# A change to a kernel

A Trainium2 kernel in raw Bass. Each change is traced through the code before it is run; then its result is given, and at the end why.

## The inputs

The reference program's inputs, by name, type and shape:

~~~text
L0_attn_x: float32 [32, 256, 128]
L0_attn_Wqkv: float32 [128, 384]
L0_attn_bqkv: float32 [384]
L0_attn_W1p: float32 [128, 64]
L0_attn_W2p: float32 [128, 64]
L0_attn_plucker_scale: float32 [16]
L0_attn_Wout: float32 [128, 128]
L0_attn_bout: float32 [128]
L0_ffn_weight_q: int8 [128, 128]
L0_ffn_weight_scale: float32 [128]
L0_ffn_bias: float32 [128]
L1_attn_Wc_down: float32 [128, 64]
L1_attn_Wq_up: float32 [64, 128]
L1_attn_Wkv_up: float32 [64, 16]
L1_attn_Wc_proj: float32 [128, 128]
L1_ffn_wqkv: float32 [2, 128, 1536]
L1_ffn_q_scale: float32 [2, 64]
L1_ffn_k_scale: float32 [2, 64]
L1_ffn_wo: float32 [2, 512, 128]
L1_ffn_ln_g: float32 [2, 128]
L1_ffn_ln_b: float32 [2, 128]
L1_ffn_w1: float32 [2, 128, 682]
L1_ffn_b1: float32 [2, 682]
L1_ffn_w2: float32 [2, 341, 128]
L1_ffn_b2: float32 [2, 128]
~~~

## The kernel

This version passes the check below. Parts that the changes do not touch are left out, as marked.

~~~python
from contextlib import ExitStack
import concourse.bass as bass
from concourse import mybir
P = 128
T = 256
NT = T // P
D = 128
H = 16
DH = D // H
R = 4
G = H // R
W = P // R
QC = 64
NC = T // QC
DEPTH = 4
QDEPTH = 6
LAG = 2
SEGS = 4
LATEST = 8
ONE = DH + 6
HW = DH + 1
NL = 6
HL = H * NL
WH = 8
WD = 64
INNER = WH * WD
WIN = 64
NW = T // WIN
HP = WH // 2
HID = 341
HCH = [(0, 128), (128, 128), (256, HID - 256)]
LN_EPS = 1e-5
Q_EPS = 1e-6
LINE_EPS2 = 1e-24
ROUND = 12582912.0
ALU = mybir.AluOpType
ACT = mybir.ActivationFunctionType
AX = mybir.AxisListType.X
# ... lines 39 to 41 left out
def build(nc, ins, out, NB, phases=("A", "B", "C0", "D0", "C1", "D1"), debug=None):
    ctx = ExitStack()
    with ctx:
        def sb(name, shape, dt=F32):
            return ctx.enter_context(nc.sbuf_tensor(name, shape, dt))
        NCONST = 19
        NSETUP = 7
        SECOND = NB + 1
# ... lines 50 to 56 left out
        def S(name):
            name = goes_on.get(name, (name,))[0]
            if name not in sems:
                sems[name] = ctx.enter_context(nc.semaphore(name))
            return sems[name]
        def at(name, count):
            return count + goes_on.get(name, (name, 0))[1] * NB
        def seen(count):
            return not isinstance(count, int) or count > 0
        def carry(eng):
            eng.sem_inc(S("carried"), 1)
        def scratch(name):
            return nc.dram_tensor(name, (NB * T, D), F32, kind="Internal").ap()
# ... lines 70 to 72 left out
        def tile_of(dram, b):
            return dram[bass.ds(b * T, T), :].rearrange("(t p) d -> p t d", p=P)
        nat = ctx.enter_context(nc.psum_tensor("nat", [P, 4, 512], F32))
        t_ps = ctx.enter_context(nc.psum_tensor("t_ps", [P, 2, 512], F32))
        bank6, bank7 = (ctx.enter_context(nc.psum_tensor(f"bank{k}", [P, 512], F32)) for k in (6, 7))
        bank4, bank5 = t_ps[:, 0], t_ps[:, 1]
        query_ps, key_ps = nat, t_ps
        ident = sb("ident", [P, P])
        ident_bf = sb("ident_bf", [P, P], BF16)
        tri_T = sb("tri_T", [P, W])
        tri = sb("tri", [P, 2, 2, QC], BF16)
        one_row = sb("one_row", [P, 1])
        neg_half = sb("neg_half", [P, 64])
# ... lines 86 to 132 left out
        lrn = sb("lrn", [P, NT * H])
        qT = sb("qT", [P, QDEPTH, G, T])
        kT = sb("kT", [P, QDEPTH, G, T])
        v_blk = sb("v_blk", [P, QDEPTH, NC, R, 2, W])
        negmax = sb("negmax", [P, R, 2, NC])
        negmax_T = sb("negmax_T", [P, W])
        pT = sb("pT", [P, 2, 2 * R * QC * (1 + 2 + 3 + 4)])
        part = sb("part", [P, 2 * T])
        inv = sb("inv", [P, NT * 2 * R, 2])
# ... lines 142 to 190 left out
        def bc(ap, n):
            return ap.unsqueeze(len(ap.shape)).broadcast_to(list(ap.shape) + [n])
        def pipeline(eng, step):
            def on(i):
                return tuple(0 <= i + s < NB for s in (1, 0, -1, -2))
            for i in range(-1, NB + 2):
                step(i, i % 2, on(i))
        def causal_pipeline(eng, parts):
            for g in range(-1, SECOND + NB + LATEST):
                for seg in range(SEGS):
                    for layer, part in enumerate(parts):
                        i = g - SECOND * layer
                        if i >= -1:
                            part(i, seg, lambda s: 0 <= i - s < NB,
                                 lambda s: -LAG * layer <= i - s < NB - LAG * (1 - layer))
        def key_chunk(jc):
            return T - QC * jc, 2 * R * (T * jc - QC * jc * (jc - 1) // 2)
        def query_unit(u):
            return NC - 1 - u // 2, u % 2
        def key_unit(u):
            return NC - 1 - query_unit(u)[0], 1 - u % 2
        def layer_of(n):
            return n // NB
        QUERY_AHEAD, KEY_AHEAD = 1, 0
        def query_bank(r):
            return query_ps[:, r]
        def key_bank(r):
            return key_ps[:, r % 2]
        def sp_causal(sp, layer):
            base = layer * NB
            def load(i, n, m):
                if layer == 1:
                    sp.wait_ge(S("stored"), 16 * (i + 1))
                    carry(sp)
                if seen(n - 3):
                    sp.wait_ge(S("xn"), n - 3)
                    carry(sp)
                if seen(n):
                    sp.wait_ge(S("xl"), 16 * n)
                    carry(sp)
                sp.dma_start(xt[:, m], tile_of(x_in if layer == 0 else x1_d, i)).then_inc(S("xl"), 16)
            def load_again(i, n, m):
                if seen(n - 3):
                    sp.wait_ge(S("res_a" if layer == 0 else "added"), n - 3)
                    carry(sp)
                if seen(n):
                    sp.wait_ge(S("xr"), 16 * n)
                    carry(sp)
                sp.dma_start(xr[:, m], tile_of(x_in if layer == 0 else x1_d, i)).then_inc(S("xr"), 16)
            def maxima_in(n, m):
                sp.wait_ge(S("ntr"), n + 1)
                carry(sp)
                for j in range(2):
                    for half in range(2):
                        rows = QC * j + W * half
                        to = qT[ONE:P:W, n % QDEPTH, 2 * j:2 * j + 2].rearrange("p k (c h w) -> p (k c) h w", c=NC, h=2)
                        sp.dma_start(to[:, :, half], negmax_T[rows:rows + W]).then_inc(S("neg"), 16)
            def xn_out(i, n, m):
                sp.wait_ge(S("xn"), n + 1)
                carry(sp)
                if seen(i):
                    sp.wait_ge(S("xn_stored"), 16 * i)
                    carry(sp)
                sp.dma_start(tile_of(xn_d, i), xn[:, m]).then_inc(S("xn_stored"), 16)
            def store(i, n, m):
                sp.wait_ge(S("added"), n + 1)
                carry(sp)
                if seen(n):
                    sp.wait_ge(S("stored"), 16 * n)
                    carry(sp)
                sp.dma_start(tile_of(x1_d if layer_of(n) == 0 else x2_d, n % NB), res[:, m]).then_inc(S("stored"), 16)
            def step(i, seg, on, late):
                def at_stage(s):
                    return i - s, base + i - s, (base + i - s) % DEPTH
                if (layer, seg) == (0, 0):
                    if on(4):
                        maxima_in(*at_stage(4)[1:])
                elif (layer, seg) == (0, 1):
                    if on(4):
                        load_again(*at_stage(4))
                elif (layer, seg) == (0, 2):
                    if on(-1):
                        load(*at_stage(-1))
                    if late(6):
                        store(*at_stage(6))
                elif (layer, seg) == (1, 0):
                    if on(5):
                        load_again(*at_stage(5))
                elif (layer, seg) == (1, 1):
                    if on(3):
                        maxima_in(*at_stage(3)[1:])
                elif (layer, seg) == (1, 2):
                    if on(-1):
                        load(*at_stage(-1))
                    if late(5):
                        store(*at_stage(5))
                elif (layer, seg) == (1, 3):
                    if on(0):
                        xn_out(*at_stage(0))
            return step
        x_in = ins["x"]
        def natural(dram, b):
            return dram[bass.ds(b * T, T), :].rearrange("(t p) d -> p t d", p=P)
        def load_shifted(sp, src, i, par, name):
            half = D // 2
            sp.dma_start(hs[:, par, :, 0:half], natural(src, i)[:, :, 0:half]).then_inc(S(name), 16)
            sp.dma_start(hs[1:P, par, 0, half:D], src[bass.ds(i * T, P - 1), half:D]).then_inc(S(name), 16)
            sp.dma_start(hs[:, par, 1, half:D], src[bass.ds(i * T + P - 1, P), half:D]).then_inc(S(name), 16)
# ... lines 299 to 369 left out
        def _(sp):
# ... lines 371 to 386 left out
            for layer in range(2):
                if f"C{layer}" not in phases:
                    continue
                if layer == 1:
# ... lines 391 to 401 left out
                sp.wait_ge(S("c_stored"), 16 * NB * (layer + 1))
                if f"D{layer}" not in phases:
                    continue
                pipeline(sp, sp_ffn(sp, layer))
# ... lines 406 to 413 left out
        def pool_causal(pool, layer):
            base = layer * NB
            tt = nc.gpsimd.tensor_tensor
            def rstd_of(n, m):
                pool.wait_ge(S("vare"), n + 1)
                tt(rstd[:], vare[:], neg_half[:, 0:NT], ALU.pow).then_inc(S("rstd"), 1)
            def line_differences(n, m):
                pool.wait_ge(S("prod"), n + 1)
                if seen(n):
                    pool.wait_ge(S("ql"), n)
                tt(lines[:], prod[:, 0], prod[:, 1], ALU.subtract).then_inc(S("lines"), 1)
            def line_squares(n, m):
                pool.wait_ge(S("lines"), n + 1)
                if seen(n):
                    pool.wait_ge(S("lss_raw"), n)
                tt(lines2[:], lines[:], lines[:], ALU.mult).then_inc(S("lines2"), 1)
            def line_norms(n, m):
                pool.wait_ge(S("lss"), n + 1)
                if seen(n):
                    pool.wait_ge(S("ql"), n)
                tt(lrn[:], lss[:], neg_half[:, 0:NT * H], ALU.pow).then_inc(S("lrn"), 1)
            def key_lines(n, m):
                pool.wait_ge(S("ql"), n + 1)
                tt(lines_of(ka, m), lines_of(qa, m, True), j_coef[:], ALU.mult).then_inc(S("kl"), 1)
            def residual_a(n, m):
                pool.wait_ge(S("xr"), 16 * (n + 1))
                if seen(n - 3):
                    pool.wait_ge(S("stored"), 16 * (n - 3))
                tt(res[:, m], xr[:, m], bias1[:], ALU.add).then_inc(S("res_a"), 1)
            def residual_b(n, m):
                pool.wait_ge(S("ffn"), n + 1)
                pool.wait_ge(S("res_a"), n + 1)
                tt(res[:, m], res[:, m], ffn[:, m], ALU.add).then_inc(S("res_out"), 1)
            def step(i, seg, on, late):
                def do(what, s, *args):
                    if on(s):
                        what(*args, base + i - s, (base + i - s) % DEPTH)
                if (layer, seg) == (0, 0):
                    do(rstd_of, 0)
                    do(residual_b, 5)
                    do(line_norms, 2)
                elif (layer, seg) == (0, 3):
                    do(key_lines, 2)
                    do(residual_a, 4)
                    do(line_differences, 1)
                    do(line_squares, 1)
                elif (layer, seg) == (1, 0):
                    do(rstd_of, 0)
            return step
        def pool_window(pool, layer):
            base = layer * NB
            tt = nc.gpsimd.tensor_tensor
            def step(i, par, on):
                if not on[1]:
                    return
                n = base + i
                def add_halves(t, a):
                    pool.wait_ge(S(f"c_rot{t}{a}"), n + 1)
                    tt(rot[:, t, a], rot[:, t, a], rot2[:, t, a], ALU.add).then_inc(S(f"c_rs{t}{a}"), 1)
# ... lines 473 to 491 left out
        def pool_ffn(pool, layer):
            base = layer * NB
            tt = nc.gpsimd.tensor_tensor
            def step(i, par, on):
                ahead, front, core, last = on
                n, nf = base + i - 1, base + i
                if core:
# ... lines 499 to 503 left out
                    else:
                        if seen(n):
                            pool.wait_ge(S("d_res"), at("d_res", n))
                        tt(hb[:], hx[:, 1 - par], b2[:], ALU.add).then_inc(S("d_hb"), 1)
                        if seen(i if not isinstance(i, int) else i):
                            pool.wait_ge(S("d_hb"), i if not isinstance(i, int) else i)
                        if seen(16 * i):
                            pool.wait_ge(S("d_x2"), 16 * i)
# ... lines 512 to 515 left out
                        pool.wait_ge(S("d_hn"), at("d_hn", nf + 1))
                    tt(drstd[:], dvare[:], neg_half[:, 0:NT], ALU.pow).then_inc(S("d_rstd"), 1)
            return step
        def lines_of(tile, m, turned=False):
            ap = tile[:, m].rearrange("p t h w -> p (t h) w")
            if not turned:
                return ap[:, :, DH:DH + NL]
            last = ap[:, :, DH + NL - 1:DH + NL]
            return bass.AP(last.tensor, last.offset, [list(last.ap[0]), [W, NT * H], [-1, NL]])
        @block.gpsimd
        def _(pool):
            nc.gpsimd.memset(neg_half[:], -0.5).then_inc(S("setup"), 1)
            nc.gpsimd.memset(v_blk[:], 0.0).then_inc(S("setup"), 1)
            nc.gpsimd.memset(qa[:], 0.0).then_inc(S("setup"), 1)
            nc.gpsimd.memset(ka[:], 0.0).then_inc(S("setup"), 1)
            pool.wait_ge(S("setup"), 4)
            for j in range(2):
                sums = v_blk[QC * j:QC * j + QC].rearrange("p m c r k w -> p (m c r k) w")
                nc.gpsimd.memset(sums[:, :, HW * j + DH:HW * j + DH + 1], 1.0).then_inc(S("setup"), 1)
                pool.wait_ge(S("setup"), 5 + j)
            nc.gpsimd.memset(ka[:].rearrange("p m t h w -> p (m t h) w")[:, :, ONE:ONE + 1], 1.0).then_inc(S("setup"), 1)
            pool.wait_ge(S("setup"), NSETUP)
            pool.wait_ge(S("consts_done"), 1)
            causal_pipeline(pool, [pool_causal(pool, layer) for layer in range(2)])
            for layer in range(2):
                if f"C{layer}" in phases:
                    if layer == 0:
                        pool.wait_ge(S("room"), 1)
                        nc.gpsimd.memset(wv[:], 1.0).then_inc(S("w_zeros"), 1)
                        nc.gpsimd.memset(hs[:], 0.0).then_inc(S("w_zeros"), 1)
                    pipeline(pool, pool_window(pool, layer))
                if f"D{layer}" in phases:
                    pipeline(pool, pool_ffn(pool, layer))
        mm = nc.tensor.matmul
        def pe_causal(pe, layer):
            base = layer * NB
            tr = nc.tensor.transpose
            def mask(tile, columns, which, r, j):
                rows = slice(QC * (r // 2), QC * (r // 2) + QC)
                mm(tile[QC * j:QC * j + QC, columns[0]:columns[1]].rearrange("p (k s) -> p k s", k=2)[:, :, columns[2]:columns[2] + QC],
                   ident_bf[rows, rows], tri[rows, which], start=True, stop=False, skip_group_check=True,
                   tile_position=(QC * (r // 2), QC * j))
            def query_scores(u, n, r, j, k):
                c, g, keys = query_unit(u)[0], 2 * j + k, QC * (query_unit(u)[0] + 1)
                return mm(query_bank(r)[QC * j:QC * j + QC, keys * k:keys * k + keys], qT[W * r:W * r + W, n % QDEPTH, g, QC * c:QC * c + QC],
                          kT[W * r:W * r + W, n % QDEPTH, g if layer == 0 else 0, 0:keys], start=False, stop=True,
                          skip_group_check=True, tile_position=(W * r, QC * j))
            def key_scores(u, n, r, j, k):
                jc, g, qs = key_unit(u)[0], 2 * j + k, key_chunk(key_unit(u)[0])[0]
                return mm(key_bank(r)[QC * j:QC * j + QC, qs * k:qs * k + qs],
                          kT[W * r:W * r + W, n % QDEPTH, g if layer_of(n) == 0 else 0, QC * jc:QC * jc + QC],
                          qT[W * r:W * r + W, n % QDEPTH, g, QC * jc:T], start=False, stop=True,
                          skip_group_check=True, tile_position=(W * r, QC * j))
            def scores(u, n, has_queries, has_keys):
                old = n - LAG
                if has_queries:
                    if u == 0:
                        pe.wait_ge(S("q_out"), 2 * n + 2)
                        pe.wait_ge(S("k_out"), 2 * n + 2)
                    if seen(8 * n + u - QUERY_AHEAD):
                        pe.wait_ge(S("max"), 8 * n + u - QUERY_AHEAD)
                if has_keys:
                    if u == 0:
                        pe.wait_ge(S("neg"), 64 * (old + 1))
                    if seen(8 * old + u - KEY_AHEAD):
                        pe.wait_ge(S("e"), 8 * old + u - KEY_AHEAD)
                (c, rp), (jc, kp) = query_unit(u), key_unit(u)
                keys, qs = QC * (c + 1), key_chunk(jc)[0]
                carry(pe)
                for r in range(2):
                    for j in range(2):
                        if has_queries:
                            mask(query_bank(2 * rp + r), (0, 2 * keys, QC * c), 0, 2 * rp + r, j)
                        if has_keys:
                            mask(key_bank(2 * kp + r), (0, 2 * qs, 0), 1, 2 * kp + r, j)
                for k in range(2):
                    for r in range(2):
                        for j in range(2):
                            if has_queries:
                                last_q = query_scores(u, n, 2 * rp + r, j, k)
                            if has_keys:
                                last_k = key_scores(u, old, 2 * kp + r, j, k)
                if has_queries:
                    last_q.then_inc(S("nat"), 1)
                if has_keys:
                    last_k.then_inc(S("t"), 1)
            def values(c, n, m):
                pe.wait_ge(S("e"), 8 * n + 2 * c + 2)
                if c == 0:
                    pe.wait_ge(S("v_out"), n + 1)
                    if seen(n):
                        pe.wait_ge(S("added"), n)
                jc = key_unit(2 * c)[0]
                qs, p0 = key_chunk(jc)
                for k in range(2):
                    for r in range(R):
                        at0 = p0 + qs * (2 * r + k)
                        last = mm(bank6[W * r:W * r + W, T * k + QC * jc:T * k + T], v_blk[:, n % QDEPTH, jc, r, k],
                                  pT[:, n % 2, at0:at0 + qs], start=(c == 0 and k == 0), stop=(c == NC - 1),
                                  skip_group_check=True, tile_position=(0, W * r))
                if c == NC - 1:
                    last.then_inc(S("pv"), 1)
            def part_T(n, m):
                pe.wait_ge(S("part"), n + 1)
                for t in range(NT):
                    for k in range(2):
                        last = tr(bank6[:, P * (2 * t + k):P * (2 * t + k) + P], part[:, T * k + P * t:T * k + P * t + P], ident[:])
                last.then_inc(S("part_T"), 1)
            def heads_out_T(n, m):
                pe.wait_ge(S("heads_out"), n + 1)
                for t in range(NT):
                    last = tr(bank6[:, P * t:P * t + P], heads_out[:, t], ident[:])
                last.then_inc(S("oT_ps"), 1)
            def project(n, m):
                pe.wait_ge(S("oT"), n + 1)
                for t in range(NT):
                    last = mm(bank6[:, D * t:D * t + D], oT[:, P * t:P * t + P],
                              (w_out if layer_of(n) == 0 else w_proj)[:], start=True, stop=True)
                last.then_inc(S("y"), 1)
            def tokens_T(n, m):
                if layer == 0:
                    pe.wait_ge(S("xq"), n + 1)
                    if seen(n - 1):
                        pe.wait_ge(S("k_out"), 2 * (n - 1))
                else:
                    pe.wait_ge(S("xn"), n + 1)
                    pe.wait_ge(S("k_out"), 2 * NB)
                    pe.wait_ge(S("q_out"), 2 * n)
                for t in range(NT):
                    last = tr(bank7[:, P * t:P * t + P], xn[:, m, t], ident[:])
# ... lines 646 to 650 left out
            def heads(n, m):
                pe.wait_ge(S("xT"), n + 1)
                for t in range(NT):
                    last = mm(bank7[:, T * t:T * t + T], xnT[:, m, P * t:P * t + P], w_qk[:], start=True, stop=True)
                last.then_inc(S("qk_ps"), 1)
            def line_points(n, m):
                pe.wait_ge(S("qk_out"), n + 1)
                for t in range(NT):
                    last = mm(bank7[:, P * t:P * t + P], xnT[:, m, P * t:P * t + P], w_p[:].rearrange("p a h c -> p (a h c)"),
                              start=True, stop=True)
                last.then_inc(S("L_ps"), 1)
            def values_of(n, m):
                pe.wait_ge(S("pl"), n + 1)
                for jc in range(NC):
                    for j in range(2):
                        mm(bank7[QC * j:QC * j + QC, QC * jc:QC * jc + QC], xnT[:, m, QC * jc:QC * jc + QC],
                           w_v[:].rearrange("p (r c) -> p r c", r=R)[:, :, 2 * DH * j:2 * DH * j + 2 * DH],
                           start=True, stop=True, skip_group_check=True, tile_position=(0, QC * j))
                for t in range(NT):
                    last = mm(bank7[:, T + D * t:T + D * t + D], xqT[:, m, P * t:P * t + P], w_int[:],
                              start=True, stop=True, skip_group_check=True)
                last.then_inc(S("v_ps"), 1)
            def heads_T(tile, jg, n, m, out):
                for g in (2 * jg, 2 * jg + 1):
                    for t in range(NT):
                        c0 = T * (g % 2) + P * t
                        last = tr(bank7[:, c0:c0 + P], tile[:, m, t, R * g:R * g + R], ident[:])
                last.then_inc(S(out), 1)
            def queries_T(jg, n, m):
                if jg == 0:
                    pe.wait_ge(S("ql"), n + 1)
                    pe.wait_ge(S("ffn"), min(n + 2, NB))
                else:
                    pe.wait_ge(S("q_out"), 2 * n + 1)
                heads_T(qa, jg, n, m, "q_ps")
            def keys_T(jg, n, m):
                if jg == 0:
                    pe.wait_ge(S("kl"), n + 1)
                    pe.wait_ge(S("q_out"), 2 * n + 2)
                else:
                    pe.wait_ge(S("k_out"), 2 * n + 1)
                heads_T(ka, jg, n, m, "k_ps")
            def latent(n, m):
                pe.wait_ge(S("xT"), n + 1)
                mm(bank7[0:64, 0:T], wc_down[:], xnT[:, m], start=True, stop=True).then_inc(S("lat_ps"), 1)
            def latent_kv_K(n, m):
                pe.wait_ge(S("lat_out"), n - base + 1)
                mm(bank7[:, 0:T], wk_up[:], latT[:, m], start=True, stop=True, skip_group_check=True)
            def latent_kv_V(n, m):
                for jc in range(NC):
                    for j in range(2):
                        last = mm(bank7[QC * j:QC * j + QC, T + QC * jc:T + QC * jc + QC], latT[:, m, QC * jc:QC * jc + QC],
                                  wv_up[:].unsqueeze(1).broadcast_to([64, 2 * R, DH]),
                                  start=True, stop=True, skip_group_check=True, tile_position=(0, QC * j))
                last.then_inc(S("v_ps"), 1)
            def latent_q(jg, n, m):
                if jg == 0:
                    pe.wait_ge(S("v_out"), n + 1)
                    pe.wait_ge(S("k_out"), 2 * n + 2)
                else:
                    pe.wait_ge(S("q_out"), 2 * n + 1)
                for g in (2 * jg, 2 * jg + 1):
                    last = mm(bank7[:, T * (g % 2):T * (g % 2) + T], wq_up[:, g], latT[:, m], start=True, stop=True,
                              skip_group_check=True)
                last.then_inc(S("q_ps"), 1)
            def step(i, seg, on, late):
                def do(what, s, *args):
                    if what is scores:
                        if on(s) or late(s + LAG):
                            scores(*args, base + i - s, on(s), late(s + LAG))
                    elif on(s):
                        what(*args, base + i - s, (base + i - s) % DEPTH)
                def do_late(what, s, *args):
                    if late(s):
                        what(*args, base + i - s, (base + i - s) % DEPTH)
                if (layer, seg) == (0, 0):
# ... lines 727 to 732 left out
                    do(scores, 3, 0)
                elif (layer, seg) == (0, 1):
                    do_late(part_T, 6)
                    do(tokens_T, 1)
                    do(scores, 3, 1)
                    do_late(heads_out_T, 6)
                    do(heads, 1)
                elif (layer, seg) == (0, 2):
                    do(scores, 3, 2)
                    do_late(project, 6)
# ... lines 743 to 745 left out
                    do_late(values, 5, 0)
                elif (layer, seg) == (0, 3):
                    do(scores, 3, 4)
                    do(queries_T, 2, 0)
                    do(scores, 3, 5)
                    do(queries_T, 2, 1)
                    do_late(values, 5, 1)
                elif (layer, seg) == (1, 0):
                    do_late(values, 5, 2)
                    do_late(values, 5, 3)
# ... lines 756 to 758 left out
                    do(scores, 2, 1)
                elif (layer, seg) == (1, 1):
                    do_late(heads_out_T, 5)
                    do(latent, 1)
                    do(scores, 2, 2)
                    do_late(project, 5)
                    do(latent_kv_K, 1)
                elif (layer, seg) == (1, 2):
                    do(scores, 2, 3)
                    do(latent_kv_V, 1)
                    do_late(values, 4, 0)
                    do(scores, 2, 4)
                    do(latent_q, 1, 0)
                elif (layer, seg) == (1, 3):
                    do(scores, 2, 5)
                    do_late(values, 4, 1)
# ... lines 775 to 777 left out
            return step
        slot_bank = [[nat[:, 2 * k + j] for j in range(2)] for k in range(2)]
        gate_bank = [slot_bank[0][0], slot_bank[0][1], slot_bank[1][0]]
        unit_ps = [nat[:, 2 * t:2 * t + 2] for t in range(NT)]
        front_bank = (bank4, bank5, bank6, bank7)
        def head_out(t):
            return unit_ps[t][:, :, 0:HP * (WD + 1)].rearrange("p r (h d) -> p r h d", h=HP)
        def pe_window(pe, layer):
            base = layer * NB
            tr = nc.tensor.transpose
            def score(t, n, par):
# ... lines 789 to 796 left out
                for r in range(2):
                    for j in range(2):
                        rows = slice(WD * r, WD * r + WD)
                        mm(ps[WIN * j:WIN * j + WIN, r], ident_bf[rows, rows], wmask_bf[rows, min(2 * t + j, 1)],
                           start=True, stop=False, skip_group_check=True, tile_position=(WD * r, WIN * j))
                for hp in range(HP):
                    for r in range(2):
                        for j in range(2):
                            w, rows = 2 * t + j, slice(WD * r, WD * r + WD)
                            k0, k1 = WIN * max(w - 1, 0), WIN * w + WIN
                            last = mm(ps[WIN * j:WIN * j + WIN, r, hp, 0:k1 - k0], wqT[rows, par, hp, WIN * w:WIN * w + WIN],
                                      wkT[rows, par, hp, k0:k1], start=False, stop=True, skip_group_check=True,
                                      tile_position=(WD * r, WIN * j))
                last.then_inc(S(f"c_score{t}"), 1)
            def probs_T(t, n):
                pe.wait_ge(S(f"c_exp{t}"), at(f"c_exp{t}", n + 1))
                for r in range(2):
                    for hp in range(HP):
                        last = tr(unit_ps[t][:, r, P * hp:P * hp + P], wprobs[:, t, r, hp], ident[:])
                last.then_inc(S(f"c_pT_ps{t}"), 1)
            def values(t, n, par):
                pe.wait_ge(S(f"c_pT{t}"), at(f"c_pT{t}", n + 1))
                if t == 0:
                    pe.wait_ge(S("c_v0"), n + 1)
                else:
                    pe.wait_ge(S("c_v1"), at("c_v1", n + 1))
                    pe.wait_ge(S("c_vm"), 32 * (n + 1))
                for r in range(2):
                    for hp in range(HP):
                        for j in range(2):
                            tokens = ((0, 0), (2, 1))[t][j]
                            last = mm(head_out(t)[WIN * j:WIN * j + WIN, r, hp], wpT[:, t, r, hp, WIN * j:WIN * j + WIN],
                                      wv[:, par, tokens, 2 * hp + r], start=True, stop=True, skip_group_check=True,
                                      tile_position=(0, WIN * j))
                last.then_inc(S(f"c_pv{t}"), 1)
            def out_T(t, n):
                pe.wait_ge(S(f"c_on{t}"), at(f"c_on{t}", n + 1))
                for hp in range(HP):
                    last = tr(unit_ps[t][:, 0, P * hp:P * hp + P], on[:, t, P * hp:P * hp + P], ident[:])
                last.then_inc(S(f"c_oT_ps{t}"), 1)
            def project(t, n):
                pe.wait_ge(S(f"c_oT{t}"), at(f"c_oT{t}", n + 1))
                for hp in range(HP):
                    last = mm(unit_ps[t][:, 1, 0:D], woT[:, t, hp], wo[:, hp],
                              start=(hp == 0), stop=(hp == HP - 1), skip_group_check=True)
                last.then_inc(S(f"c_y{t}"), 1)
            def qk(nf, t, a, par):
                k = 2 * (1 - a) + t
                if a == 1 and t == 1:
                    pe.wait_ge(S("c_hT"), nf + 1)
                free = f"c_qT{k}" if k < 2 else f"c_kT{k - 2}"
                if seen(nf):
                    pe.wait_ge(S(free), nf)
                mm(front_bank[k][:], hT[:, par, P * t:P * t + P], w3[:, INNER * a:INNER * a + INNER],
                   start=True, stop=True).then_inc(S(f"c_qk{t}{a}"), 1)
            def val(nf, t, par):
                pe.wait_ge(S(f"c_rot{t}1"), nf + 1)
                mm(front_bank[t][:], hT[:, par, P * t:P * t + P], w3[:, 2 * INNER:3 * INNER],
                   start=True, stop=True).then_inc(S(f"c_v{t}_ps"), 1)
            def heads_T(nf, a):
                for j in range(2):
# ... lines 858 to 872 left out
            def hidden_T(nf, par):
                pe.wait_ge(S("c_hs"), 48 * (nf + 1))
                if seen(nf):
                    pe.wait_ge(S("c_kT1"), nf)
                for t in range(NT):
                    last = tr(front_bank[3][:, P * t:P * t + P], hs[:, par, t], ident[:])
                last.then_inc(S("c_xT"), 1)
# ... lines 880 to 918 left out
        def pe_ffn(pe, layer):
            base = layer * NB
            def step(i, par, on):
                ahead, front, core, last = on
                n, nf, no, cp = base + i - 1, base + i, base + i - 2, 1 - par
                if core:
# ... lines 925 to 927 left out
                    for c, (c0, m) in enumerate(HCH):
                        mm(gate_bank[c][0:m, 0:T], w1[:, HID + c0:HID + c0 + m],
                           hnT[:, cp], start=True, stop=True, skip_group_check=True).then_inc(S(f"d_g{c}"), 1)
                if front:
                    pe.wait_ge(S("d_hn"), at("d_hn", nf + 1))
# ... lines 933 to 955 left out
        def _(pe):
            pe.wait_ge(S("consts_done"), 1)
            mm(bank6[:, 0:D], b_vrow[:], w_out[:], start=True, stop=True).then_inc(S("bv_ps"), 1)
            pe.wait_ge(S("setup_dve"), 1)
            causal_pipeline(pe, [pe_causal(pe, layer) for layer in range(2)])
# ... lines 961 to 971 left out
        def act_causal(act, layer):
            base = layer * NB
            copy = nc.scalar.copy
            def exponentials(u, n, m):
                act.wait_ge(S("t"), 8 * n + u + 1)
                if seen(n - 1):
                    act.wait_ge(S("pv"), n - 1)
                jc, kp = key_unit(u)
                qs, p0 = key_chunk(jc)
                p0 += 4 * qs * kp
                nc.scalar.activation(pT[:, n % 2, p0:p0 + 4 * qs].rearrange("p (r s) -> p r s", r=2),
                                     key_ps[:, :, 0:2 * qs], ACT.Exp).then_inc(S("e"), 1)
            def part_out(n, m):
                act.wait_ge(S("pv"), n + 1)
                if seen(n):
                    act.wait_ge(S("part_T"), n)
                copy(part[:], bank6[:]).then_inc(S("part"), 1)
            def transposed_out(n, m):
                act.wait_ge(S("oT_ps"), n + 1)
                if seen(n):
                    act.wait_ge(S("y"), n)
                copy(oT[:], bank6[:, 0:T]).then_inc(S("oT"), 1)
# ... lines 994 to 1006 left out
            def points_out(n, m):
                act.wait_ge(S("L_ps"), n + 1)
                if seen(n - 1):
                    act.wait_ge(S("prod"), n - 1)
                copy(pl[:, n % 2].rearrange("p a (t h) c -> p t a (h c)", t=NT),
                     bank7[:, 0:T].rearrange("p (t a c) -> p t a c", t=NT, a=2)).then_inc(S("pl"), 1)
            def values_out(n, m):
                act.wait_ge(S("v_ps"), n + 1)
                if seen(n - QDEPTH + 1):
                    act.wait_ge(S("pv"), n - QDEPTH + 1)
                for j in range(2):
                    rows = slice(QC * j, QC * j + QC)
                    first = v_blk[rows, n % QDEPTH, 0, 0, 0, HW * j:HW * j + 1]
                    to = bass.AP(first.tensor, first.offset, [list(first.ap[0]), [2 * W, NC * R], [W, 2], [1, DH]])
                    c0 = 0 if layer == 0 else T
                    last = copy(to, bank7[rows, c0:c0 + T].rearrange("p (a k d) -> p a k d", k=2, d=DH))
                last.then_inc(S("v_out"), 1)
            def queries_out(jg, n, m):
                act.wait_ge(S("q_ps"), 2 * n + jg + 1)
                if seen(n - QDEPTH + 1):
                    act.wait_ge(S("t"), 8 * (n - QDEPTH + 1))
                copy(qT[:, n % QDEPTH, 2 * jg:2 * jg + 2].rearrange("p g t -> p (g t)"), bank7[:]).then_inc(S("q_out"), 1)
            def keys_out(jg, n, m):
                act.wait_ge(S("k_ps"), 2 * n + jg + 1)
                if seen(n - QDEPTH + 1):
                    act.wait_ge(S("t"), 8 * (n - QDEPTH + 1))
                copy(kT[:, n % QDEPTH, 2 * jg:2 * jg + 2].rearrange("p g t -> p (g t)"), bank7[:]).then_inc(S("k_out"), 1)
            def key_out(n, m):
                act.wait_ge(S("v_ps"), n + 1)
                if seen(n - QDEPTH + 1):
                    act.wait_ge(S("t"), 8 * (n - QDEPTH + 1))
                nc.scalar.activation(kT[:, n % QDEPTH, 0], bank7[:, 0:T], ACT.Identity, bias=one_row[:]).then_inc(S("k_out"), 2)
            def step(i, seg, on, late):
                def do(what, s, *args):
                    if on(s):
                        what(*args, base + i - s, (base + i - s) % DEPTH)
                def do_late(what, s, *args):
                    if late(s):
                        what(*args, base + i - s, (base + i - s) % DEPTH)
# ... lines 1046 to 1089 left out
            def softmax(t, n, par):
                act.wait_ge(S(f"c_bias{t}"), at(f"c_bias{t}", n + 1))
                for r in range(2):
                    for hp in range(HP):
                        h = 2 * hp + r
                        last = nc.scalar.activation(wprobs[:, t, r, hp], unit_ps[t][:, r, P * hp:P * hp + P], ACT.Exp,
                                                    bias=wbias[:, t, r, hp:hp + 1], scale=q_rn[:, par, t, h:h + 1])
                last.then_inc(S(f"c_exp{t}"), 1)
            def probs_out(t, n):
                act.wait_ge(S(f"c_pT_ps{t}"), at(f"c_pT_ps{t}", n + 1))
                copy(wpT[:, t].rearrange("p r h q -> p (r h q)"),
                     unit_ps[t].rearrange("p r k -> p (r k)")).then_inc(S(f"c_pT{t}"), 1)
            def out_T(t, n):
                act.wait_ge(S(f"c_oT_ps{t}"), at(f"c_oT_ps{t}", n + 1))
                copy(woT[:, t].rearrange("p h q -> p (h q)"), unit_ps[t][:, 0]).then_inc(S(f"c_oT{t}"), 1)
            def square(nf, t, a):
                act.wait_ge(S(f"c_qk{t}{a}"), nf + 1)
                if seen(nf):
                    act.wait_ge(S("c_ss_raw"), at("c_ss_raw", 2 * nf - a))
                nc.scalar.activation(sq[:, a, t], front_bank[2 * (1 - a) + t][:], ACT.Square).then_inc(S(f"c_sq{t}{a}"), 1)
            def val_out(nf, t, par):
                act.wait_ge(S(f"c_v{t}_ps"), at(f"c_v{t}_ps", nf + 1))
                if seen(nf - 1):
                    act.wait_ge(S("c_pv1"), at("c_pv1", nf - 1))
                    act.wait_ge(S("c_vm"), 32 * (nf - 1))
                copy(wv[:, par, t, :, 0:WD], front_bank[t][:].rearrange("p (h d) -> p h d", h=WH)).then_inc(S(f"c_v{t}"), 1)
            def heads_out(nf, a, par):
                for j in range(2):
                    act.wait_ge(S(f"c_T{a}{j}"), nf + 1)
                    if seen(nf - 1):
                        act.wait_ge(S("c_score1"), at("c_score1", nf - 1))
                    copy((wkT if a else wqT)[:, par, 2 * j:2 * j + 2].rearrange("p h t -> p (h t)"),
                         front_bank[2 * a + j][:]).then_inc(S(f"c_kT{j}" if a else f"c_qT{j}"), 1)
# ... lines 1123 to 1178 left out
        def _(act):
            causal_pipeline(act, [act_causal(act, layer) for layer in range(2)])
            for layer in range(2):
                if f"C{layer}" in phases:
                    pipeline(act, act_window(act, layer))
                if f"D{layer}" in phases:
                    act.wait_ge(S("w_ready"), layer + 1)
                    pipeline(act, act_ffn(act, layer))
        def dve_causal(dve, layer):
            base = layer * NB
            v = nc.vector
            def negmax_of(u, n, m):
                dve.wait_ge(S("nat"), 8 * n + u + 1)
                if u == 0 and seen(n):
                    dve.wait_ge(S("ntr"), n)
                c, rp = query_unit(u)
                keys = QC * (c + 1)
                v.tensor_reduce(negmax[:, 2 * rp:2 * rp + 2, :, c],
                                query_ps[:, 2 * rp:2 * rp + 2, 0:2 * keys].rearrange("p r (k s) -> p r k s", k=2), axis=AX,
                                op=ALU.max, negate=True).then_inc(S("max"), 1)
            def negmax_rows(n, m):
                dve.wait_ge(S("max"), 8 * n + 8)
                if seen(n):
                    dve.wait_ge(S("neg"), 64 * n)
                v.transpose(negmax_T[:], negmax[:].rearrange("p r k c -> p (r k c)")).then_inc(S("ntr"), 1)
            def divide_a(n, m):
                dve.wait_ge(S("part_T"), n + 1)
                both = bank6[:].rearrange("p (a w) -> p a w", w=W)[:, :, 0:2 * HW].rearrange("p a (j d) -> p a j d", d=HW)
                v.reciprocal(inv[:], both[:, :, :, DH]).then_inc(S("inv"), 1)
            def divide_b(n, m):
                dve.wait_ge(S("inv"), n + 1)
                both = bank6[:].rearrange("p (a w) -> p a w", w=W)[:, :, 0:2 * HW].rearrange("p a (j d) -> p a j d", d=HW)
                for t in range(NT):
                    some = slice(2 * R * t, 2 * R * t + 2 * R)
                    last = v.tensor_tensor(heads_out[:, t].rearrange("p (j a d) -> p a j d", j=2, d=DH), both[:, some, :, 0:DH],
                                           bc(inv[:, some], DH), ALU.mult)
                last.then_inc(S("heads_out"), 1)
            def add_out(n, m):
                dve.wait_ge(S("y"), n + 1)
                if layer_of(n) == 0:
                    dve.wait_ge(S("res_out"), n + 1)
                else:
                    dve.wait_ge(S("xr"), 16 * (n + 1))
                    if seen(n - 3):
                        dve.wait_ge(S("stored"), 16 * (n - 3))
                v.tensor_tensor(res[:, m].rearrange("p t d -> p (t d)"), bank6[:, 0:T],
                                (res if layer_of(n) == 0 else xr)[:, m].rearrange("p t d -> p (t d)"),
                                ALU.add).then_inc(S("added"), 1)
            def norm_a(n, m):
                dve.wait_ge(S("xl"), 16 * (n + 1))
                for t in range(NT):
                    last = v.bn_stats(stats[:, t], xt[:, m, t])
                last.then_inc(S("stats"), 1)
                dve.wait_ge(S("stats"), n + 1)
                carry(dve)
                for t in range(NT):
                    last = v.bn_aggr(mv[:, t], stats[:, t])
                last.then_inc(S("mv"), 1)
                dve.wait_ge(S("mv"), n + 1)
                v.tensor_scalar(vare[:], mv[:, :, 1], LN_EPS, None, ALU.add).then_inc(S("vare"), 1)
            def norm_b(n, m):
                dve.wait_ge(S("rstd"), n + 1)
                if seen(n - 3):
                    dve.wait_ge(S("X_ps"), n - 3)
                if layer == 1:
                    if seen(n - base - 3):
                        dve.wait_ge(S("xn_stored"), 16 * (n - base - 3))
                for t in range(NT):
                    last = v.tensor_scalar(xn[:, m, t], xt[:, m, t], mv[:, t, 0:1], rstd[:, t:t + 1],
                                           ALU.subtract, ALU.mult)
                last.then_inc(S("xn"), 1)
            def norm_c(n, m):
                dve.wait_ge(S("xn"), n + 1)
                v.tensor_reduce(amax[:], xn[:, m], axis=AX, op=ALU.max, apply_absolute_value=True).then_inc(S("amax"), 1)
                dve.wait_ge(S("amax"), n + 1)
                v.tensor_scalar(xscale[:, m], amax[:], Q_EPS, 1.0 / 127.0, ALU.max, ALU.mult).then_inc(S("xscale"), 1)
                dve.wait_ge(S("xscale"), n + 1)
                v.reciprocal(xinv[:], xscale[:, m]).then_inc(S("xinv"), 1)
# ... lines 1257 to 1262 left out
            def heads_in(n, m):
                dve.wait_ge(S("qk_ps"), n + 1)
                if seen(n - 3):
                    dve.wait_ge(S("k_ps"), 2 * (n - 3))
                ps = bank7[:].rearrange("p (t a h d) -> p a t h d", t=NT, a=2, h=H)
                b = b_qk[:].rearrange("p t (a h d) -> p a t h d", a=2, h=H)
                v.tensor_tensor(qa[:, m, :, :, 0:DH], ps[:, 0], b[:, 0], ALU.add)
                v.tensor_tensor(ka[:, m, :, :, 0:DH], ps[:, 1], b[:, 1], ALU.add).then_inc(S("qk_out"), 1)
            def line_products(n, m):
                dve.wait_ge(S("pl"), n + 1)
                if seen(n):
                    dve.wait_ge(S("lines"), n)
                for a, b0, count, c0 in ((0, 1, 3, 0), (1, 2, 2, 3), (2, 3, 1, 5)):
                    other = pl[:, n % 2, 1, :, b0:b0 + 1]
                    turned = bass.AP(other.tensor, other.offset, [list(other.ap[0]), [-4 * NT * H, 2], [4, NT * H], [1, count]])
                    last = v.tensor_tensor(prod[:, :, :, c0:c0 + count],
                                           pl[:, n % 2, :, :, a:a + 1].broadcast_to([P, 2, NT * H, count]), turned, ALU.mult)
                last.then_inc(S("prod"), 1)
            def line_sums(n, m):
                dve.wait_ge(S("lines2"), n + 1)
                if seen(n):
                    dve.wait_ge(S("lrn"), n)
                v.tensor_reduce(lss[:], lines2[:], axis=AX, op=ALU.add).then_inc(S("lss_raw"), 1)
                dve.wait_ge(S("lss_raw"), n + 1)
                v.tensor_scalar(lss[:], lss[:], LINE_EPS2, None, ALU.max).then_inc(S("lss"), 1)
            def query_lines(n, m):
                dve.wait_ge(S("lrn"), n + 1)
                v.tensor_tensor(lines_of(qa, m), lines[:], bc(lrn[:], NL), ALU.mult).then_inc(S("ql"), 1)
            def ffn_out(n, m):
                dve.wait_ge(S("v_out"), n + 1)
                if seen(n - 3):
                    dve.wait_ge(S("res_out"), n - 3)
                for t in range(NT):
                    last = v.scalar_tensor_tensor(ffn[:, m, t], bank7[:, T + D * t:T + D * t + D], xscale[:, m, t:t + 1],
                                                  ws_b[:], ALU.mult, ALU.mult)
                last.then_inc(S("ffn"), 1)
            def latent_out(n, m):
                dve.wait_ge(S("lat_ps"), n - base + 1)
                if seen(n - 3):
                    dve.wait_ge(S("q_ps"), 2 * (n - 3))
                v.tensor_copy(latT[:, m], bank7[0:64, 0:T]).then_inc(S("lat_out"), 1)
            def step(i, seg, on, late):
                def do(what, s, *args):
                    if on(s):
                        what(*args, base + i - s, (base + i - s) % DEPTH)
                def do_late(what, s, *args):
                    if late(s):
                        what(*args, base + i - s, (base + i - s) % DEPTH)
# ... lines 1311 to 1354 left out
        def dve_window(dve, layer):
# ... lines 1356 to 1375 left out
            def square_sums(nf, a):
# ... lines 1377 to 1386 left out
                dve.wait_ge(S("c_ss_raw"), at("c_ss_raw", count + 1))
                v.tensor_scalar(wss[:, a], wss[:, a], LINE_EPS2, None, ALU.max).then_inc(S("c_ss"), 1)
            def negmax_of(t, n, par):
                dve.wait_ge(S(f"c_score{t}"), at(f"c_score{t}", n + 1))
                v.tensor_reduce(wnegmax[:, t].rearrange("p r h -> p (r h)"),
                                unit_ps[t].rearrange("p r (h k) -> p (r h) k", h=HP), axis=AX, op=ALU.max,
                                negate=True).then_inc(S(f"c_max{t}"), 1)
                dve.wait_ge(S(f"c_max{t}"), at(f"c_max{t}", n + 1))
                dve.wait_ge(S("c_rn"), at("c_rn", n + 1))
                v.tensor_tensor(wbias[:, t], wnegmax[:, t], q_rn[:, par, t].rearrange("p (h r) -> p r h", r=2),
                                ALU.mult).then_inc(S(f"c_bias{t}"), 1)
            def divide(t, n):
                dve.wait_ge(S(f"c_pv{t}"), at(f"c_pv{t}", n + 1))
                v.reciprocal(winv[:, t], head_out(t)[:, :, :, WD]).then_inc(S(f"c_inv{t}"), 1)
                dve.wait_ge(S(f"c_inv{t}"), at(f"c_inv{t}", n + 1))
                v.tensor_tensor(on[:, t].rearrange("p (h r d) -> p r h d", h=HP, r=2), head_out(t)[:, :, :, 0:WD],
                                bc(winv[:, t], WD), ALU.mult).then_inc(S(f"c_on{t}"), 1)
            def add_out(t, n, par):
                dve.wait_ge(S(f"c_y{t}"), n + 1)
                if t == 0:
                    dve.wait_ge(S("c_hx"), 16 * (n + 1))
                    if seen(16 * (n - 1)):
                        dve.wait_ge(S("c_stored"), 16 * (n - 1))
                v.tensor_tensor(hy[:, par, t], unit_ps[t][:, 1, 0:D], hx[:, par, t],
                                ALU.add).then_inc(S(f"c_added{t}"), 1)
# ... lines 1412 to 1526 left out
def laid_out(i):
    import numpy as np
    f = np.float32
    PI, PJ = [0, 0, 0, 1, 1, 2], [1, 2, 3, 2, 3, 3]
# ... lines 1531 to 1549 left out
    a["j_coef"] = rows(np.repeat(np.tile(np.asarray(i["L0_attn_plucker_scale"]), NT), NL).reshape(NT * H, NL))
    a["j_sign"] = rows(np.tile(np.array([1, -1, 1, 1, -1, 1], f), (NT * H, 1)))
# ... lines 1552 to 1566 left out
    a["mask_f"] = np.tile(tri, (R, 1)).astype(f)
# ... lines 1568 to 1579 left out
    a["wmask_f"] = np.tile(m, (2, 1)).astype(f)
    for l in range(2):
# ... lines 1582 to 1584 left out
        qs, ks = g("q_scale"), g("k_scale")
        swap = lambda x: np.concatenate([x[hd:], x[:hd]])
        a[f"qk_sc_{l}"] = rows(np.tile(np.stack([qs, swap(qs), ks, swap(ks)]), (NT, 1, 1)))
# ... lines 1588 to 1594 left out
        a[f"b2_{l}"] = rows(np.tile(g("b2"), (NT, 1)))
        a[f"lgb_{l}"] = np.stack([g("ln_g"), g("ln_b")], axis=1)
    return {k: np.ascontiguousarray(x) for k, x in a.items()}
def kernel(**inputs):
# ... lines 1599 to 1604 left out
    ins = {k: nc.dram_tensor(f"in_{k}", a.shape, mybir.dt.from_np(a.dtype), kind="ExternalInput").ap()
           for k, a in arrays.items()}
    out = nc.dram_tensor("out_0", (nb * T, D), F32, kind="ExternalOutput").ap()
# ... lines 1608 to 1611 left out
~~~

## The check

Each version is built for the chip and then run in the instruction-level simulator with its race detector on. The run must end, and the outputs must be finite and agree with the reference within bounds. A version can fail by a data race, a semaphore race, a deadlock, NaN or inf, wrong values, a read of memory that it has not written, or a refusal by the build. The simulator fills memory that was never written with NaN and refuses most reads of bytes that still belong to an earlier tile. The race detector takes semaphore waits and drains, with what follows from them, as order. Queue order serves between TensorE's matmuls and transposes, except in the row-tile case below; on another engine it does not order a compute instruction's write after an earlier compute instruction's read, whatever the distance. It also counts as data races, when nothing orders them, two engines on one PSUM bank and 32-partition quadrant, reads included; two matmuls from different row tiles of one tiling mode into one bank and quadrant; and two Pool instructions in which different Q7 cores both read or both write the same 16 partitions, the cores being counted from each operand's start partition. A wait on an engine's compute instruction covers its earlier compute instructions. Most reads of SBUF or PSUM bytes last written under another tensor's name are refused, padding included.

## Change 1, to the kernel above

~~~diff
--- before.py
+++ after.py
@@ -239,6 +239,8 @@
                 sp.dma_start(xr[:, m], tile_of(x_in if layer == 0 else x1_d, i)).then_inc(S("xr"), 16)
             def maxima_in(n, m):
                 sp.wait_ge(S("ntr"), n + 1)
+                if n < LAG:
+                    sp.wait_ge(S("beside"), 8 * n + 8)
                 carry(sp)
                 for j in range(2):
                     for half in range(2):
@@ -558,7 +560,7 @@
             def query_scores(u, n, r, j, k):
                 c, g, keys = query_unit(u)[0], 2 * j + k, QC * (query_unit(u)[0] + 1)
                 return mm(query_bank(r)[QC * j:QC * j + QC, keys * k:keys * k + keys], qT[W * r:W * r + W, n % QDEPTH, g, QC * c:QC * c + QC],
-                          kT[W * r:W * r + W, n % QDEPTH, g if layer == 0 else 0, 0:keys], start=False, stop=True,
+                          kT[W * r:W * r + W, n % QDEPTH, g if layer_of(n) == 0 else 0, 0:keys], start=False, stop=True,
                           skip_group_check=True, tile_position=(W * r, QC * j))
             def key_scores(u, n, r, j, k):
                 jc, g, qs = key_unit(u)[0], 2 * j + k, key_chunk(key_unit(u)[0])[0]
@@ -567,14 +569,21 @@
                           qT[W * r:W * r + W, n % QDEPTH, g, QC * jc:T], start=False, stop=True,
                           skip_group_check=True, tile_position=(W * r, QC * j))
             def scores(u, n, has_queries, has_keys):
-                old = n - LAG
+                old = n - LAG if has_keys else n
+                new = n if has_queries else old
                 if has_queries:
                     if u == 0:
                         pe.wait_ge(S("q_out"), 2 * n + 2)
                         pe.wait_ge(S("k_out"), 2 * n + 2)
                     if seen(8 * n + u - QUERY_AHEAD):
                         pe.wait_ge(S("max"), 8 * n + u - QUERY_AHEAD)
+                elif u == 0:
+                    pe.wait_ge(S("max"), 8 * n)
+                if not has_keys and seen(8 * n + u):
+                    pe.wait_ge(S("beside"), 8 * n + u)
                 if has_keys:
+                    if 8 * old + u == 0:
+                        pe.wait_ge(S("beside"), 8 * LAG)
                     if u == 0:
                         pe.wait_ge(S("neg"), 64 * (old + 1))
                     if seen(8 * old + u - KEY_AHEAD):
@@ -584,20 +593,19 @@
                 carry(pe)
                 for r in range(2):
                     for j in range(2):
-                        if has_queries:
-                            mask(query_bank(2 * rp + r), (0, 2 * keys, QC * c), 0, 2 * rp + r, j)
-                        if has_keys:
-                            mask(key_bank(2 * kp + r), (0, 2 * qs, 0), 1, 2 * kp + r, j)
+                        mask(query_bank(2 * rp + r), (0, 2 * keys, QC * c), 0, 2 * rp + r, j)
+                        mask(key_bank(2 * kp + r), (0, 2 * qs, 0), 1, 2 * kp + r, j)
                 for k in range(2):
                     for r in range(2):
                         for j in range(2):
-                            if has_queries:
-                                last_q = query_scores(u, n, 2 * rp + r, j, k)
-                            if has_keys:
-                                last_k = key_scores(u, old, 2 * kp + r, j, k)
-                if has_queries:
+                            last_q = query_scores(u, new, 2 * rp + r, j, k)
+                            last_k = key_scores(u, old, 2 * kp + r, j, k)
+                if not has_keys:
                     last_q.then_inc(S("nat"), 1)
-                if has_keys:
+                    last_k.then_inc(S("beside"), 1)
+                else:
+                    if has_queries:
+                        last_q.then_inc(S("nat"), 1)
                     last_k.then_inc(S("t"), 1)
             def values(c, n, m):
                 pe.wait_ge(S("e"), 8 * n + 2 * c + 2)
~~~

### Trace

1. The diff, in order.
 - `maxima_in` gains, for `n < LAG`, `sp.wait_ge(S("beside"), 8 * n + 8)`. It guards the DMAs into the ONE rows of `qT`.
 - `query_scores` chooses the `kT` group by `layer_of(n)` instead of `layer`.
 - `scores` sets `old` to `n` without keys and `new` to `old` without queries. It adds waits on `max` (8n) and `beside` (8n+u, and 8*LAG once).
 - Masks and scores of both kinds now always run, into `nat` banks 0-3 and `t_ps` banks 4-5. `nat`, `t` and the new `beside` are incremented by case.

2. Which calls take which case? `do` enters `scores` when `on(s) or late(s + LAG)`.
 - Layer 0 (s=3): `on` is 0 <= i-3 < NB. `late(5)` is 0 <= i-5 < NB-2, so i-3 runs from 2 to NB-1. Keys are missing only for n=0 and n=1, and there is no case without queries.
 - Layer 1 (s=2, base NB): `on` is 0 <= i-2 < NB. `late(4)` is -2 <= i-4 < NB, so i-2 runs from 0 to NB+1. Queries are missing for n=2NB and n=2NB+1, where old is 2NB-2 and 2NB-1.

 The outer loop reaches i = NB+LATEST-1 = NB+7, so both tail trips are issued for s=2.

3. First trips: does the extra key work at n=0 read unwritten data? With old=0, the u==0 waits `q_out` >= 2 and `k_out` >= 2 cover all four groups of `qT` and `kT` slot 0. At u=0, `8 * n + u` is 0 and `seen` skips the wait. At u=1 the wait is `beside` >= 1, supplied by `last_k` of u=0. The ONE rows of `qT` come from the zeros in `qa` through the transposes, so they are finite. No unwritten read is found here.

4. Can two row tiles collide in banks 4-5? `key_bank(r)` is `r % 2`, so r=0 and r=2 share a bank across successive units, from row tiles 0 and 64. The wait `beside` >= 8n+u puts each unit behind completion of the preceding unit's last matmul. The Trainium skill's tensor-engine page says matmuls complete in program order, and the check counts a wait as covering earlier instructions. From n=0,u=7 to n=1,u=0 the wait is `beside` >= 8, which holds once eight increments have landed. At n=2, old=0, u=0 the condition `8 * old + u == 0` gives `beside` >= 16, exactly 8*LAG. After that the `e` wait orders each unit behind the exponentials. These uses are ordered.

5. Does SP's write of the maxima meet the extra key reads? For n=0 the write needs `ntr` >= 1, which follows `max` >= 8. That covers the query reads but not the `last_k` chain of u=7. The added `beside` >= 8 covers it, and n=1 needs 16. PE reaches these counts without needing `neg`: `neg` is first asked for at n=2. No cycle forms, and the DMA stays behind the readers.

6. The group index. In steady trips `layer_of(n)` equals the pipeline's layer. In the tail `new` is 2NB-2 or 2NB-1, whose layer is 1, so group 0 of `kT` is read, as `key_out` wrote it. The slot `n % QDEPTH` uses the same n as the key scores beside it. The shapes also fit: at c=3, keys=256 and two halves fill 512 columns, one bank.

7. Middle trip, for instance n=3 with both kinds: old=1 and new=3. The order of masks and scores matches the earlier branches. `nat` goes with `last_q` and `t` with `last_k`, so counts remain eight per n. Nothing differs there.

8. First tail trip, n=2NB, u=0. `has_queries` is false, so the line is `elif u == 0: pe.wait_ge(S("max"), 8 * n)`, asking for 16NB. `negmax_of` increments `max` once per unit, after `dve.wait_ge(S("nat"), 8 * n + u + 1)`. Real query trips n=0..2NB-1 supply 8*2NB = 16NB increments of `nat`, so `max` can reach 16NB. The wait passes, and it also protects banks 0-3 from DVE's last reads.

9. Second tail trip, n=2NB+1, u=0. Is the same expression attainable? It asks for `max` >= 8*(2NB+1) = 16NB+8. With NB=2, for example, trips 0..3 give 32, n=4 asks for 32, and n=5 asks for 40. In the tail the branch taken is the final `else` with `has_queries` false, so only `last_k.then_inc(S("t"), 1)` fires and `nat` stays at 16NB. Any further `negmax_of` call would wait for `nat` >= 16NB+1, so `max` cannot rise past 16NB within this phase.

10. Could something hidden lift it? The DVE step is left out, as are the name aliases in `goes_on` and the layer 1 lines holding unit 0. Unit 0 has to be called in layer 1, because the printed `negmax_of`, `exponentials` and `values` count eight units per n. If a window semaphore did continue `max`, its increments from `negmax_of(t, ...)` would wait on `c_score`. PE issues those scores only after `causal_pipeline` returns, behind the blocked wait. So no later producer can rescue this count.

11. What follows from the block? PE never issues the key scores of old=2NB-1. Hence `t`, `e`, `pv`, `y`, `added` and the last `stored` of layer 1 do not arrive, and PE never enters its later phases. ACT sits in `exponentials` on `t` >= 8n+u+1. The run cannot end.

12. Other tail places, briefly: each query bank has one fixed r, so its score row tile W*r does not change between units. No earlier collision shows there.

13. Weighing: the start-up path closes through `beside`, and the index change is harmless. The fault is the second tail trip's `max` wait, eight counts above everything that `max` can receive. It is met on every schedule, with no earlier race or NaN in the printed lines. The forecast is a hang of PE near the end of the causal phase.

Verdict before the run: it deadlocks (chance of passing: 3 in 100).

### Result

The version deadlocked.

~~~text
DeadlockException: Deadlock detected!
simulate(): machine quiescent with 13 timeline(s) still parked — deadlock:
  Core 0: PE is stuck at I-26116 (EventSemaphore, just before kernel.py:557): max (Sem169) is 512 and must be >= 520. Everything found on this core that adds to it has run; DVE I-49908 (TensorReduce, kernel.py:1204) is the last in program order.
  Core 0: ACT is stuck at I-41331 (EventSemaphore, just before kernel.py:990): t (Sem170) is 504 and must be >= 505. PE I-26141 (Matmult, kernel.py:567) would add 1, but comes 25 instructions after I-26116, where PE is stuck; 7 more instructions would add to it.
  Core 0: PL is stuck at I-4820 (Memset, kernel.py:546): room (Sem114) is 0 and must be >= 1. SP I-1631 (EventSemaphore, jus
~~~

## Trying a fix

Step 9 found this fault: `pe.wait_ge(S("max"), 8 * n)` asks for 520 on the second trip without queries, where `max` ends at 512. With NB = 32 these are 16NB+8 and 16NB. ACT's `t` at 504, needing 505, is the unissued u=0 of old=63. The message is cut at SP.

~~~diff
--- before.py
+++ after.py
@@ -579,5 +579,5 @@
                         pe.wait_ge(S("max"), 8 * n + u - QUERY_AHEAD)
                 elif u == 0:
-                    pe.wait_ge(S("max"), 8 * n)
+                    pe.wait_ge(S("max"), 16 * NB)
                 if not has_keys and seen(8 * n + u):
                     pe.wait_ge(S("beside"), 8 * n + u)
~~~

Both trips without queries now ask for 16NB, which the last real query unit supplies, so DVE's reads of banks 0-3 still precede the extra writes. Each query bank keeps its row tile, and `t` on the later `last_k` covers those writes for later phases. The other printed counts close. The risk lies in phases C and D, never reached in the failed run, whose first use of `nat` rests partly on left-out waits. Chance of passing: 88 in 100.

The patched version passed the check.

The run confirms that 16NB on both tail trips lets the causal phase end and that the later phases pass; the patched version was not run on a chip. The patch cures the fault, gives up nothing of the change and leaves a redundant wait on the second trip. The forecast's "phases C and D, never reached in the failed run" is false for Pool, which already stood at `pool.wait_ge(S("room"), 1)` in phase C0.

## Why change 1 failed

A wait whose target lies above the total of all increments never ends. That rule comes from the code and the message. Before the change, `scores` asked for `max` only under `has_queries`, and trips without queries wrote no query bank, so none was needed. A chip would hang too, since the Trainium skill's page on hangs names unsatisfiable semaphore waits as a cause; this was not run.

The trace in hindsight. The trace's forecast of a deadlock was right, and step 9 decided it. Recounted: step 2's tail trips are n = 64 and 65, with old = 62 and 63. Step 10 rested partly on left-out lines (the DVE step, `goes_on`, unit 0 of layer 1). The message settles that doubt: everything found that adds to `max` had run. The patched version keeps the `beside` waits and the `layer_of(n)` index, and its pass agrees with steps 3 to 6, which found no fault there.

To carry over. When a change adds a semaphore wait for pipeline trips that run past the last real item, compute its target on the last such trip and compare it with the total of all increments, since the first tail trip may pass exactly at the total.
